# A change to a kernel

A Trainium2 kernel in Tile. Each change is traced through the code before it is run; then its result is given, and at the end why.

## The kernel

This version passes the check below. Parts that the changes do not touch are left out, as marked.

~~~python
from contextlib import ExitStack
import concourse.bass as bass
import concourse.tile as tile
from concourse import mybir
from concourse.masks import make_identity
from concourse._compat import with_exitstack
F32 = mybir.dt.float32
I32 = mybir.dt.int32
AF = mybir.ActivationFunctionType
ALU = mybir.AluOpType
AX = mybir.AxisListType
@with_exitstack
def tile_attention_dcnv3_block(
    ctx: ExitStack,
# ... lines 15 to 20 left out
):
    nc = tc.nc
    B, H, W, C = x.shape
    N = H * W
    P = 128
    NT = N // P
    NU = N // 256
    CQ = wq.shape[1]
    G, KP = 16, 9
    GC = C // G
    S = G * KP
    NOM = 3 * S
    HID = fc1_w.shape[1]
    NH = HID // P
    WP = W + 4
    WIN = 5
# ... lines 37 to 39 left out
    const = ctx.enter_context(tc.tile_pool(name="const", bufs=1))
    dram = ctx.enter_context(tc.tile_pool(name="dram", bufs=1, space=bass.MemoryType.DRAM))
    p2 = ctx.enter_context(tc.tile_pool(name="p2", bufs=2))
    p3 = ctx.enter_context(tc.tile_pool(name="p3", bufs=3))
    sm = ctx.enter_context(tc.tile_pool(name="sm", bufs=4))
    gp = ctx.enter_context(tc.tile_pool(name="gp", bufs=1))
    ps = ctx.enter_context(tc.tile_pool(name="ps", bufs=2, space=bass.MemoryType.PSUM))
    p1 = ctx.enter_context(tc.tile_pool(name="p1", bufs=1))
    main = ctx.enter_context(ExitStack())
    kv = main.enter_context(tc.tile_pool(name="kv", bufs=1))
    p8 = main.enter_context(tc.tile_pool(name="p8", bufs=8))
    win = main.enter_context(tc.tile_pool(name="win", bufs=6))
    ps_e = main.enter_context(tc.tile_pool(name="ps_e", bufs=1, space=bass.MemoryType.PSUM))
    ps_a = main.enter_context(tc.tile_pool(name="ps_a", bufs=1, space=bass.MemoryType.PSUM))
    ident = const.tile([P, P], F32, name="ident")
    make_identity(nc, ident)
    every = const.tile([P, P], F32, name="every")
    nc.vector.memset(every, 1.0)
    minus_half = const.tile([P, 2], F32, name="minus_half")
    nc.vector.memset(minus_half, -0.5)
    loads = []
    def loaded(t, src, now=False):
        if now:
            nc.scalar.dma_start(t, src)
        else:
            loads.append(lambda: nc.scalar.dma_start(t, src))
    def weight(src, name, now=False):
        t = const.tile([P, src.shape[0] // P, src.shape[1]], F32, name=name)
        loaded(t, src.rearrange("(k p) m -> p k m", p=P), now)
        return t
    def bcast(src, n, name, now=False):
        t = const.tile([P, n], F32, name=name)
        loaded(t, src.partition_broadcast(P), now)
        return t
    def per_channel(src, name, p=P):
# ... lines 75 to 81 stand in the diff
    for odd in range(2):
        t = const.tile([P, C // P, 4, CQ], F32, name=f"wkq{odd}")
        v = const.tile([P, 1], F32, name=f"bkq{odd}")
        for r in range(4):
            i = (r // 2 + odd) % 2
            nc.vector.tensor_copy(t[:, :, r, :], raw[:, :, i, :])
            nc.scalar.dma_start(v[r * CQ : (r + 1) * CQ, :], (bk, bq)[i].rearrange("(p o) -> p o", o=1))
        wkq.append(t.rearrange("p k r m -> p k (r m)"))
        bkq.append(v)
    wv_s = weight(wv, "wv_s", True)
    bv_s = bcast(bv, C, "bv_s", True)
    gamma_s = bcast(gamma, 1, "gamma_s")
    g1, b1 = per_channel(ln1_g, "g1"), per_channel(ln1_b, "b1")
    inw = weight(inproj_w, "inw")
    inb = bcast(inproj_b, C, "inb")
    dw = const.tile([P, C // P, KP], F32, name="dw")
    for k in range(C // P):
        loaded(dw[:, k, :], dw_w[:, :, 0, k * P : (k + 1) * P].rearrange("i j p -> p (i j)"))
# ... lines 100 to 107 left out
    om_w = const.tile([P, C // P, NOM], F32, name="om_w")
    om_b = const.tile([P, NOM], F32, name="om_b")
    def ordered(dst, offs, masks):
        nc.vector.tensor_copy(
            dst[:, : 2 * S].rearrange("p (t k g) -> p t k g", t=2, k=KP),
            offs.rearrange("p (g k t) -> p t k g", g=G, k=KP),
        )
        nc.vector.tensor_copy(
            dst[:, 2 * S :].rearrange("p (k g) -> p k g", k=KP),
            masks.rearrange("p (g k) -> p k g", g=G),
        )
    for k in range(C // P):
        raw = p1.tile([P, 2, NOM], F32, tag="om", name=f"raw_{k}")[:, 0, :]
        nc.sync.dma_start(raw[:, : 2 * S], off_w[k * P : (k + 1) * P, :])
        nc.sync.dma_start(raw[:, 2 * S :], mask_w[k * P : (k + 1) * P, :])
        ordered(om_w[:, k, :], raw[:, : 2 * S], raw[:, 2 * S :])
    raw = p1.tile([P, 2, NOM], F32, tag="om", name="raw_b")[:, 0, :]
    nc.sync.dma_start(raw[:, : 2 * S], off_b.partition_broadcast(P))
    nc.sync.dma_start(raw[:, 2 * S :], mask_b.partition_broadcast(P))
    ordered(om_b, raw[:, : 2 * S], raw[:, 2 * S :])
    zeros = p1.tile([P, WIN * C], F32, tag="acc", name="zeros")
    nc.vector.memset(zeros, 0.0)
    xp = dram.tile([B, H + 4, WP, C], F32, name="xp")
    himg = []
    for b in range(B):
        for y in (0, H + 2):
            nc.gpsimd.dma_start(
                xp[b, y : y + 2].rearrange("y w c -> (y w c)").rearrange("(p f) -> p f", p=P),
                zeros[:, : 2 * WP * C // P],
            )
        for w in (0, W + 2):
            nc.gpsimd.dma_start(
                xp[b, 2 : 2 + H, w : w + 2, :].rearrange("y w c -> y (w c)"), zeros[:H, : 2 * C]
            )
        h = dram.tile([P, C // P, H + 2, W], F32, tag=f"himg{b}", name=f"himg{b}")
        for y in (0, H + 1):
            nc.gpsimd.dma_start(h[:, :, y, :], zeros[:, : 2 * W].rearrange("p (k w) -> p k w", k=2))
        himg.append(h)
    hs = gp.tile([P, C // P, 6, WP], F32, name="hs")
    nc.vector.memset(hs, 0.0)
# ... lines 148 to 156 stand in the diff
    V = [kv.tile([P, 2, C + 1], F32, name=f"V{u}") for u in range(NU)]
    for v in V:
        nc.vector.memset(v[:, :, C : C + 1], 1.0)
    qd = dram.tile([B * NU, CQ, 256], F32, name="qd")
    vd = dram.tile([NU, P, 2, C], F32, name="vd")
    rall = gp.tile([P, B * NU, 2], F32, name="rall")
    least = gp.tile([P, 2, G], F32, name="least")
    nc.vector.memset(least, 1.0)
    most_ = gp.tile([P, 2, G], F32, name="most_")
    nc.vector.memset(most_, 1.0)
    def statistics(st, srcs, name):
        n = len(srcs)
        st["mv"] = mv = sm.tile([P, 2, 2], F32, tag="mv", name=f"mv_{name}")
        raw = sm.tile([P, 2, nc.vector.BN_STATS_DIM], F32, tag="st", name=f"st_{name}")
        for i, s in enumerate(srcs):
            nc.vector.bn_stats(raw[:, i, :], s)
        for i in range(n):
            nc.vector.bn_aggr(mv[:, i, :], raw[:, i, :])
        st["r"] = r = sm.tile([P, 2], F32, tag="rstd", name=f"rstd_{name}")
        nc.gpsimd.tensor_scalar(r[:, :n], mv[:, :n, 1], EPS, None, ALU.add)
        nc.gpsimd.tensor_tensor(r[:, :n], r[:, :n], minus_half[:, :n], ALU.pow)
    def shift(st, name, n=2):
        st["nm"] = sm.tile([P, 2], F32, tag="nm", name=f"nm_{name}")
        nc.vector.scalar_tensor_tensor(
            st["nm"][:, :n], st["mv"][:, :n, 0], -1.0, st["r"][:, :n], ALU.mult, ALU.mult
        )
    def normalised(st, srcs, name):
        nm = st["nm"]
        st["xn"] = xn = p1.tile([P, 2, C], F32, tag="xn", name=f"xn_{name}")
        for i, s in enumerate(srcs):
# ... lines 187 to 189 left out
    def scaled(pt, g, b, name, m=256):
        hT = p3.tile([P, C // P, 256], F32, tag="cT", name=f"hT_{name}")
        for k in range(C // P):
            nc.scalar.activation(
                hT[:, k, :m], pt[:, k, :m], AF.Identity, bias=b[:, k : k + 1], scale=g[:, k : k + 1]
            )
        return hT
    idle = const.tile([P, 1], F32, name="idle")
# ... lines 198 to 200 left out
    def rows4(r):
        return slice(r * CQ, (r + 1) * CQ)
    def transposed(src, name, n=2, pool=None, tag="m"):
        pt = (pool or ps).tile([P, C // P, 256], F32, tag=tag, name=f"pt_{name}")
        for k in range(C // P):
            for i in range(n):
                nc.tensor.transpose(
                    pt[:, k, i * P : (i + 1) * P], src[:, i, k * P : (k + 1) * P], ident
                )
        return pt
    T = 60.0
    WHEN = {
        "first": {
            "load": -30.0, "turn": 0.0, "copy": 0.6, "keys": 4.3, "key_bias": 5.4, "values": 5.5,
            "value_bias": 7.4,
        },
        "project": {
            "load": -8.0, "turn": 14.59, "copy": 19.06, "keys": 20.23, "key_bias": 21.3, "values": 24.48,
            "value_bias": 27.18,
        },
        "attention": {
            "load": -20.0, "e0": -5.48, "x0": -3.77, "e1": 1.23, "w0": 3.99, "w1": 6.55, "w2": 8.71,
            "w3": 18.86, "x1": 20.1, "e2": 24.15, "x2": 24.96, "w5": 27.12, "e3": 30.32, "w11": 32.05,
# ... lines 224 to 232 left out
        "front": {
            "inverse": 0.67, "residual": 1.94, "stats": 3.81, "shift": 4.26, "norm": 6.3, "turn": 8.65,
            "scale": 10.32, "project_in": 20.46, "store": 24.02, "keep": 37.44,
        },
        "plan": {
            "load": -32.0, "tap0": -4.53, "tap1": -4.08, "tap2": -1.32, "tap3": -0.19, "tap4": 7.76,
            "row": 12.0, "tap5": 16.0, "tap6": 25.94, "tap7": 25.95, "tap8": 25.98, "turn": 28.86,
# ... lines 240 to 264 left out
    def project(b, u):
        n = f"{b}_{u}"
        first = b == 0
        odd = u % 2
        st = {}
        def load():
            if first:
                xs = p8.tile([P, 2, C], F32, tag="ex", name=f"xs_{n}")
# ... lines 273 to 288 left out
        def key_bias():
            pkq = st["pkq"]
            for i in range(2):
                rows = rows4(2 * odd + i)
# ... lines 293 to 296 left out
            rows = rows4(2 - 2 * odd)
# ... lines 298 to 300 left out
        def values():
            st["pv"] = pv = ps.tile([P, 2, C], F32, tag="m", name=f"pv_{n}")
            for i in range(2):
                for k in range(C // P):
                    nc.tensor.matmul(
                        pv[:, i, :], lhsT=st["xT"][:, k, i * P : (i + 1) * P], rhs=wv_s[:, k, :],
                        start=(k == 0), stop=(k == 1),
                    )
# ... lines 309 to 322 left out
    class Attention:
# ... lines 324 to 331 left out
            self.x = p2.tile([P, 2, C], F32, tag="x1", name=f"x1_{self.n}")
# ... lines 333 to 371 left out
        def exponentials(self, g):
            for r in range(4):
                ex = p8.tile([P, 2, 256], F32, tag="ex", name=f"ex_{self.n}_{g}_{r}")
                nc.scalar.activation(ex, self.es[r], AF.Exp)
                self.ex[g, r] = ex
        def weighted(self, g, r):
# ... lines 378 to 381 left out
            ex = self.ex.pop((g, r))
# ... lines 383 to 398 left out
    def front(att):
        b, u, n = att.b, att.u, att.n
        st = {}
# ... lines 402 to 407 left out
        def residual():
            for i in range(2):
                nc.vector.scalar_tensor_tensor(
                    att.x[:, i, :], att.acc[i][:, :C], st["rg"][:, i : i + 1], att.x[:, i, :],
                    ALU.mult, ALU.add,
# ... lines 413 to 417 left out
        def turn():
            st["pt"] = transposed(st["xn"], f"f_{n}")
        def scale():
            st["hT"] = scaled(st["pt"], g1, b1, f"f{n}")
            for k in range(C // P):
                nc.sync.dma_start(
                    himg[b][:, k, 1 + 4 * u : 5 + 4 * u, :],
                    st["hT"][:, k, :].rearrange("p (r w) -> p r w", w=W),
                )
        def keep():
            nc.vector.tensor_add(att.x, att.x, ob.unsqueeze(1).to_broadcast([P, 2, C]))
            nc.sync.dma_start(x1d_[b * NU + u], att.x)
        def project_in():
            st["pp"] = ps.tile([P, 2, C], F32, tag="m", name=f"pp_{n}")
# ... lines 432 to 437 left out
        def store():
            xq = p1.tile([P, 2, C], F32, tag="xq", name=f"xq_{n}")
            nc.vector.tensor_add(xq, st["pp"], inb.unsqueeze(1).to_broadcast([P, 2, C]))
            for r in range(2):
                nc.sync.dma_start(
                    xp[b, 2 + 4 * u : 6 + 4 * u, 2 : 2 + W, :].rearrange("(q r) w c -> r w q c", r=2)[r],
                    xq[r * W : (r + 1) * W, :, :],
                )
        return {
            "inverse": inverse, "residual": residual, "stats": stats,
            "shift": lambda: shift(st, f"f{n}"), "norm": norm, "turn": turn, "scale": scale,
            "project_in": project_in, "store": store, "keep": keep,
        }
    def plan(b, u, wns, general):
        n = f"{b}_{u}"
        st = {}
        def load(r0, r1):
            for k in range(C // P):
                nc.sync.dma_start(
                    hs[:, k, r0:r1, 2 : 2 + W], himg[b][:, k, 4 * u + r0 : 4 * u + r1, :]
                )
        def tap(j, k):
            if (j, k) == (0, 0):
                st["cv"] = p1.tile([P, C // P, 256], F32, tag="cv", name=f"cv_{n}")
            acc = st["cv"][:, k, :].rearrange("p (r w) -> p r w", w=W)
            src = hs[:, k, j // 3 : j // 3 + 4, 1 + j % 3 : 1 + j % 3 + W]
            if j == 0:
                nc.scalar.activation(
                    acc, src, AF.Identity, bias=dwb[:, k : k + 1], scale=dw[:, k, 0:1]
                )
            else:
                nc.vector.scalar_tensor_tensor(acc, src, dw[:, k, j : j + 1], acc, ALU.mult, ALU.add)
# ... lines 470 to 472 left out
        def turn():
            st["pc"] = ps.tile([P, 2, C], F32, tag="m", name=f"pc_{n}")
            for i in range(2):
                for k in range(C // P):
                    nc.tensor.transpose(
                        st["pc"][:, i, k * P : (k + 1) * P], st["cv"][:, k, i * P : (i + 1) * P], ident
# ... lines 479 to 483 left out
        def turn2():
            st["pt"] = transposed(st["xn"], f"p_{n}")
        def gelu():
            pt = st["pt"]
            st["ge"] = p3.tile([P, C // P, 256], F32, tag="cT", name=f"ge_{n}")
            for k in range(C // P):
                nc.scalar.activation(
                    st["ge"][:, k, :], pt[:, k, :], AF.Gelu, bias=bd[:, k : k + 1], scale=gd[:, k : k + 1]
                )
        def heads(i):
            st["po", i] = ps.tile([P, NOM], F32, tag="m", name=f"po_{n}_{i}")
# ... lines 495 to 499 left out
        def biased(i):
            if i == 0:
                st["om"] = p1.tile([P, 2, NOM], F32, tag="om", name=f"om_{n}")
                st["ml"] = st["om"][:, :, 2 * S :].rearrange("p i (k g) -> p i k g", g=G)
            nc.vector.tensor_add(st["om"][:, i, :], st["po", i], om_b)
        def mask_exp():
            om = st["om"]
            if general:
                mm = sm.tile([P, 2, G], F32, tag="mm", name=f"mm_{n}")
                for i in range(2):
                    ml = st["ml"][:, i]
                    nc.vector.tensor_reduce(mm[:, i, :], ml.rearrange("p k g -> p g k"), AX.X, ALU.max)
                    nc.vector.tensor_sub(ml, ml, mm[:, i].unsqueeze(1).to_broadcast([P, KP, G]))
            nc.scalar.activation(om[:, :, 2 * S :], om[:, :, 2 * S :], AF.Exp)
        def outer_hat(i):
            if i == 0:
                st["hat"] = p1.tile([P, 3, 2, 2, S], F32, tag="hat", name=f"hat_{n}")
            hat = st["hat"]
            xy = st["om"][:, :, : 2 * S].rearrange("p i (t s) -> p i t s", t=2)
            nc.scalar.activation(hat[:, 2 * i], xy, AF.Relu, scale=(-1.0, 1.0)[i])
        def inner_hat():
            hat = st["hat"]
            nc.vector.scalar_tensor_tensor(
                hat[:, 1], hat[:, 0], 1.0, hat[:, 2], ALU.subtract, ALU.subtract, reverse0=True
            )
        def nearer():
            st["am"] = am = p1.tile([P, 2, S], F32, tag="am", name=f"am_{n}")
# ... lines 527 to 532 stand in the diff
                nc.vector.tensor_reduce(
                    ms[:, i, :], st["ml"][:, i].rearrange("p k g -> p g k"), AX.X, ALU.add
                )
        def count():
            far = p1.tile([P, 2, C], F32, tag="cv", name=f"far_{n}")[:, :, :S]
            nc.scalar.activation(far, st["am"], AF.Sign, bias=minus_half[:, 0:1], scale=-float(2**25))
            nc.scalar.activation(
                far, far, AF.Relu, accum_out=cnt[:, b * NU + u : b * NU + u + 1]
            )
        def invert():
            st["mr"] = mr = sm.tile([P, 2, G], F32, tag="mr", name=f"mr_{n}")
            nc.vector.reciprocal(mr, st["ms"])
        def bounds():
            nc.vector.tensor_tensor(least, least, st["ms"], ALU.min)
            nc.vector.tensor_tensor(most_, most_, st["ms"], ALU.max)
        def weigh():
            nc.vector.tensor_mul(
                st["ml"], st["ml"], st["mr"].unsqueeze(2).to_broadcast([P, 2, KP, G])
            )
            nc.sync.dma_start(omd_[b * NU + u], st["om"].rearrange("p i m -> p (i m)"))
        def near():
            st["mk"] = mk = p1.tile([P, 2, S], F32, tag="mk", name=f"mk_{n}")
            nc.vector.scalar_tensor_tensor(
                mk, st["am"], 0.0, st["om"][:, :, 2 * S :], ALU.is_ge, ALU.mult
            )
        def mask(i):
            hy = st["hat"][:, :, i, 1, :]
            nc.vector.tensor_mul(hy, hy, st["mk"][:, i].unsqueeze(1).to_broadcast([P, 3, S]))
        def product(i):
            if i == 0:
                st["us"] = p1.tile([P, 2, 3, 3, WIN, G], F32, tag="us", name=f"us_{n}")
            hat = st["hat"]
            st["pr"] = pr = p1.tile([P, 3, 3, 3, 3, G], F32, tag="pr", name=f"pr_{n}_{i}")
            nc.vector.tensor_mul(
                pr.rearrange("p a b c d g -> p a b (c d g)"),
                hat[:, :, i, 1, :].unsqueeze(1).to_broadcast([P, 3, 3, S]),
                hat[:, :, i, 0, :].unsqueeze(2).to_broadcast([P, 3, 3, S]),
            )
        def over_y(i, copies=False):
            pr, ut = st["pr"], st["us"][:, i]
            def at(jy, ky):
                return pr[:, :, jy, :, ky, :]
            if copies:
                nc.scalar.copy(ut[:, :, :, 0, :], at(0, 0))
                nc.scalar.copy(ut[:, :, :, 4, :], at(2, 2))
                return
            nc.vector.tensor_add(ut[:, :, :, 1, :], at(0, 1), at(1, 0))
            nc.vector.tensor_add(ut[:, :, :, 2, :], at(0, 2), at(1, 1))
            nc.vector.tensor_add(ut[:, :, :, 3, :], at(1, 2), at(2, 1))
            nc.vector.tensor_add(ut[:, :, :, 2, :], ut[:, :, :, 2, :], at(2, 0))
        def over_x(copies=False):
            us = st["us"]
            if copies:
                wns[b, u] = p1.tile([P, 2, WIN, WIN, G], F32, tag="wn", name=f"wn_{n}")
            wn = wns[b, u]
            def col(jx, kx):
                return us[:, :, jx, kx, :, :]
            if copies:
                nc.scalar.copy(wn[:, :, :, 0, :], col(0, 0))
                nc.scalar.copy(wn[:, :, :, 4, :], col(2, 2))
                return
            nc.vector.tensor_add(wn[:, :, :, 1, :], col(0, 1), col(1, 0))
            nc.vector.tensor_add(wn[:, :, :, 2, :], col(0, 2), col(1, 1))
            nc.vector.tensor_add(wn[:, :, :, 3, :], col(1, 2), col(2, 1))
            nc.vector.tensor_add(wn[:, :, :, 2, :], wn[:, :, :, 2, :], col(2, 0))
# ... lines 598 to 600 left out
        d["row"] = lambda: load(5, 6)
        for j in range(6, 9):
            d[f"tap{j}"] = lambda j=j: taps(j)
        d |= {
# ... lines 605 to 609 left out
            "weigh": weigh, "near": near, "mask0": lambda: mask(0), "mask1": lambda: mask(1),
# ... lines 611 to 619 left out
    def rows_at(b, y):
        if (b, y) not in shifted:
            t = win.tile([P, WIN, C], F32, tag="win", name=f"win_{b}_{y + 2}")
            for r in range(2):
                row0 = xp[b, y + 2 + r, 0:1, :]
                nc.sync.dma_start(
                    t[r * W : (r + 1) * W, :, :].rearrange("p d c -> p (d c)"),
                    bass.AP(xp.tensor, row0.offset, [[C, W], [1, WIN * C]]),
# ... lines 628 to 630 left out
    def sample(b, u, wns, sps):
        n = f"{b}_{u}"
        st = {}
        def rows(i, r):
            st["src", i, r] = rows_at(b, 4 * u + 2 * i + r - 2)
        def times(i, r):
            if i == 0 and r == 0:
                sps[b, u] = p1.tile([P, 2, C], F32, tag="sp", name=f"sp_{n}")
            src = st["src", i, r]
            st[r] = (p2 if r else p1).tile([P, WIN, C], F32, tag="add" if r else "acc", name=f"pw_{n}_{i}_{r}")
            nc.vector.tensor_mul(
                st[r].rearrange("p d (g c) -> p (d g) c", c=GC),
                src.rearrange("p d (g c) -> p (d g) c", c=GC),
                wns[b, u][:, i, r]
                .rearrange("p d g -> p (d g)").unsqueeze(2).to_broadcast([P, WIN * G, GC]),
# ... lines 646 to 648 left out
        def across(i, j):
            acc = st[0]
# ... lines 651 to 668 left out
    def finish(x1, sp, name, n=2, after=None):
        m = n * P
        st = {}
        def parts():
            return [st["x1"][:, i, :] for i in range(n)]
        def turn():
            st["x1"] = x1() if callable(x1) else x1
            st["pt"] = transposed(sp() if callable(sp) else sp, f"s_{name}", n)
        def copy():
            pt = st["pt"]
            st["sT"] = p3.tile([P, C // P, 256], F32, tag="cT", name=f"sT_{name}")
            nc.scalar.copy(st["sT"][:, :, :m], pt[:, :, :m])
        def project_out():
            st["po"] = po = ps.tile([P, 2, C], F32, tag="m", name=f"pout_{name}")
# ... lines 683 to 688 left out
        def added():
            nc.vector.tensor_add(st["x1"][:, :n, :], st["x1"][:, :n, :], st["po"][:, :n, :])
        def norm():
            normalised(st, parts(), f"b{name}")
        def raised():
            x1n = st["x1"][:, :n, :]
            nc.vector.tensor_add(x1n, x1n, f2b.unsqueeze(1).to_broadcast([P, n, C]))
        def turn2():
            st["pt"] = transposed(st["xn"], f"b_{name}", n)
        def scale():
            st["hT"] = scaled(st["pt"], g2, b2, f"b{name}", m)
        def hidden(c):
            st["ph", c] = ph = ps.tile([P, 256], F32, tag="m", name=f"ph_{name}_{c}")
# ... lines 702 to 706 left out
        def gelu(c):
            if c == 0:
                st["gT"] = gp.tile([P, NH, 256], F32, tag="gT", name=f"gT_{name}")
# ... lines 710 to 712 left out
        def narrowed(i):
            if i == 0:
                st["pm"] = ps.tile([P, 2, C], F32, tag="m", name=f"pmlp_{name}")
# ... lines 716 to 721 left out
        def end():
            nc.vector.tensor_add(st["x1"][:, :n, :], st["x1"][:, :n, :], st["pm"][:, :n, :])
            if after:
                after(st["x1"])
# ... lines 726 to 738 left out
    def back(b, u, sps):
        st = {}
        def load():
            st["x1"] = p2.tile([P, 2, C], F32, tag="x1b", name=f"x1b_{b}_{u}")
            nc.sync.dma_start(st["x1"], x1d_[b * NU + u])
        steps = finish(
            lambda: st["x1"], lambda: sps[b, u], f"{b}_{u}",
            after=lambda x1: nc.sync.dma_start(out_[b, u], x1),
        )
        return {"load": load} | steps
    def whole(general):
        shifted.clear()
        wns, sps = {}, {}
        steps = []
        def put(slot, stage, some, later=0.0):
            for name, fn in some.items():
                steps.append((slot * T + WHEN[stage][name] + later, len(steps), fn))
        for b in range(B):
            for u in range(NU):
                s = b * NU + u
                if b == 0:
                    put(-1, "first", project(b, u), 3.6 * u - 1.8 + WHEN["attention"]["e0"])
                else:
                    put(s - NU, "project", project(b, u))
                    i = u // 4 * 4 + u % 2 * 2
                    t = max(WHEN["attention"][f"w{j}"] for j in (i, i + 1))
                    steps.append(((NU * b - 1) * T + t + 0.5, len(steps), lambda u=u: value_load(u)))
                att = Attention(b, u, general)
                some = att.steps()
                if general and u == 0:
                    put(s, "general", {"e0": some.pop("e0"), "x0": some.pop("x0")})
                put(s, "attention", some)
                put(s, "tables", {k: lambda f=f: ready(f) for k, f in TABLES.items()})
                put(s + 1, "front", front(att))
                put(s + 2, "plan", plan(b, u, wns, general))
                put(s + 3, "sample", sample(b, u, wns, sps))
                put(s + 3, "back", back(b, u, sps))
        if not general:
            steps += [(3.5 * i - 55.0, len(steps) + i, fn) for i, fn in enumerate(loads)]
        steps.sort(key=lambda x: x[:2])
        with tc.manual_schedule(engines={nc.tensor.engine, nc.vector.engine, nc.scalar.engine, nc.gpsimd.engine}):
# ... lines 780 to 785 stand in the diff
    safe = p1.tile([P, B * NU * 2], F32, tag="am", name="safe")
    flat = rall.rearrange("p u i -> p (u i)")
    nc.vector.tensor_scalar(safe, flat, 1e9, None, ALU.is_le)
    nc.vector.scalar_tensor_tensor(safe, flat, 1e-15, safe, ALU.is_ge, ALU.mult)
# ... lines 790 to 966 stand in the diff
    "inproj_w", "inproj_b", "outproj_w", "outproj_b", "ln2_g", "ln2_b", "fc1_w", "fc1_b", "fc2_w", "fc2_b",
]
_INS = ["x"] + [f"L0_conv_{n}" for n in _L0] + [f"L1_conv_{n}" for n in _L1]
def kernel(**inputs):
    import numpy as _np
    import concourse.bacc as _bacc
    import concourse.tile as _tile
    from concourse import mybir as _mybir
    from concourse.bass_utils import run_bass_kernel_spmd as _run
    nc = _bacc.Bacc("TRN2", target_bir_lowering=False, num_devices=1)
    arrays, args = {}, []
    for name in _INS:
        a = _np.ascontiguousarray(inputs[name])
        if a.ndim == 0:
            a = a.reshape(1)
        arrays[f"in_{name}_dram"] = a
        args.append(nc.dram_tensor(f"in_{name}_dram", a.shape, _mybir.dt.from_np(a.dtype), kind="ExternalInput").ap())
    shape = tuple(arrays["in_x_dram"].shape)
    o = nc.dram_tensor("out_0_dram", shape, _mybir.dt.float32, kind="ExternalOutput").ap()
# ... lines 986 to 989 left out
~~~

## The check

Each version is built for the chip and then run in the instruction-level simulator with its race detector on. The run must end, and the outputs must be finite and agree with the reference within bounds. A version can fail by a data race, a semaphore race, a deadlock, NaN or inf, wrong values, a read of memory that it has not written, or a refusal by the build. The simulator fills memory that was never written with NaN and refuses most reads of bytes that still belong to an earlier tile. Tile gives a tile its slot at its first write; tiles of one tag take their slots in the order in which the code first writes them, while other ready work may be reordered; a deadlock over slots is found when the kernel is built.

## Change 1, to the kernel above

~~~diff
--- before.py
+++ after.py
@@ -75,7 +75,7 @@
         t = const.tile([p, src.shape[0] // p], F32, name=name)
         loaded(t, src.rearrange("(k p) -> p k", p=p))
         return t
-    raw = const.tile([P, C // P, 2, CQ], F32, name="raw_qk")
+    raw = p1.tile([P, C // P, 2, CQ], F32, tag="cv", name="raw_qk")
     for i, w in enumerate((wk, wq)):
         nc.sync.dma_start(raw[:, :, i, :], w.rearrange("(k p) m -> p k m", p=P))
     wkq, bkq = [], []
@@ -148,9 +148,44 @@
     x1d = dram.tile([B * N, C], F32, name="x1d")
     spd = dram.tile([B * N, C], F32, name="spd")
     omd = dram.tile([B * NU * P, 2 * NOM], F32, name="omd")
+    amd = dram.tile([B * NU * P, 2 * S], F32, name="amd")
     x1d_ = x1d.rearrange("(u q p) c -> u p q c", q=2, p=P)
     spd_ = spd.rearrange("(u q p) c -> u p q c", q=2, p=P)
     omd_ = omd.rearrange("(u p) m -> u p m", p=P)
+    amd_ = amd.rearrange("(u p) m -> u p m", p=P)
+    UN = B * NU
+    tab_s = dram.tile([2 * S, 4], F32, name="tab_s")
+    tab_u = dram.tile([UN, 2], F32, name="tab_u")
+    tab_n = dram.tile([2 * S], F32, name="tab_n")
+    def numbers(t, pattern, base, cm=0):
+        ti = p1.tile([P, 2 * S], I32, tag="am", name="numbers")[: t.shape[0], : t.shape[1]]
+        nc.gpsimd.iota(ti, pattern=pattern, base=base, channel_multiplier=cm)
+        nc.vector.tensor_copy(t, ti)
+    tab = p1.tile([P, WIN * C], F32, tag="acc", name="tab")
+    byp = tab[0:1, : 8 * S].rearrange("p (s f) -> p s f", f=4)
+    numbers(byp[:, :, 0], [[0, 2 * KP], [1, G]], 0)
+    numbers(byp[:, :, 1], [[0, 2], [1, 3], [0, 3 * G]], -1)
+    numbers(byp[:, :, 2], [[0, 6], [1, 3], [0, G]], -1)
+    numbers(byp[:, :, 3], [[1, 2], [0, S]], 0)
+    nc.vector.scalar_tensor_tensor(byp[:, :, 2], byp[:, :, 3], 2.0, byp[:, :, 2], ALU.mult, ALU.add)
+    nc.gpsimd.dma_start(tab_s.rearrange("(o s) f -> o (s f)", o=1), tab[0:1, : 8 * S])
+    tab = p1.tile([P, 2 * S], F32, tag="mk", name="tab_b")
+    byu = tab[0:1, : 2 * UN].rearrange("p (s f) -> p s f", f=2)
+    numbers(byu[:, :, 0], [[H + 4, B], [0, NU]], 0)
+    numbers(byu[:, :, 1], [[0, B], [4, NU]], 0)
+    nc.gpsimd.dma_start(tab_u.rearrange("(o s) f -> o (s f)", o=1), tab[0:1, : 2 * UN])
+    tab = p1.tile([P, 2 * S], F32, tag="mk", name="tab_c")
+    numbers(tab[0:1, :], [[1, 2 * S]], 1)
+    nc.gpsimd.dma_start(tab_n.rearrange("(o s) -> o s", o=1), tab[0:1, :])
+    where = gp.tile([P, 3], F32, name="where")
+    numbers(where[:, 0:1], [[0, 1]], 0, 1)
+    for r in range(2):
+        numbers(where[r * W : (r + 1) * W, 1:2], [[0, 1]], 0, 1)
+        nc.vector.memset(where[r * W : (r + 1) * W, 2:3], float(r))
+    rev = gp.tile([P, UN], F32, name="rev")
+    numbers(rev, [[-1, UN]], UN)
+    g16 = gp.tile([P, G], F32, name="g16")
+    numbers(g16, [[1, G]], 0)
     cnt = gp.tile([P, B * NU], F32, name="cnt")
     nc.vector.memset(cnt, 0.0)
     kTs = [[kv.tile([P, P], F32, name=f"kT{i}_{j}") for j in range(NT // 4)] for i in range(2)]
@@ -527,6 +562,7 @@
             nc.vector.tensor_tensor(
                 am, st["hat"][:, 1, :, 0, :], st["hat"][:, 1, :, 1, :], ALU.min
             )
+            nc.sync.dma_start(amd_[b * NU + u], am.rearrange("p i s -> p (i s)"))
         def sums():
             st["ms"] = ms = sm.tile([P, 2, G], F32, tag="ms", name=f"ms_{n}")
             for i in range(2):
@@ -780,6 +816,126 @@
             for _, _, fn in steps:
                 fn()
     whole(False)
+    FAR = float(4 * max(H, W))
+    BIG = 4096.0
+    ptr = gp.tile([P, 1], F32, name="ptr")
+    nc.vector.memset(ptr, BIG)
+    tot = gp.tile([P, 2], F32, name="tot")
+    scal = gp.tile([P, 40], F32, name="scal")
+    ints = gp.tile([P, 11], I32, name="ints")
+    nears = gp.tile([P, 4, GC], F32, name="nears")
+    chosen = gp.tile([P, UN], F32, name="chosen")
+    def gather(dst, src, idx):
+        nc.gpsimd.indirect_dma_start(
+            out=dst, out_offset=None, in_=src, in_offset=bass.IndirectOffsetOnAxis(ap=idx, axis=0)
+        )
+    def scatter(dst, idx, src):
+        nc.gpsimd.indirect_dma_start(
+            out=dst, out_offset=bass.IndirectOffsetOnAxis(ap=idx, axis=0), in_=src, in_offset=None
+        )
+    def wide(n, name):
+        return p8.tile([P, 2, 256], F32, tag="ex", name=name).rearrange("p i f -> p (i f)")[:, :n]
+    def far_round(units):
+        names = {}
+        def col(name, n=1):
+            if name not in names:
+                names[name] = sum(w for _, w in names.values()), n
+            o, n = names[name]
+            return scal[:, o : o + n]
+        def integer(k, src):
+            nc.vector.tensor_copy(ints[:, k : k + 1], src)
+            return ints[:, k : k + 1]
+        V_, st = nc.vector, {}
+        def unit():
+            t = wide(units, "f_u")
+            V_.scalar_tensor_tensor(t, cnt[:, :units], 0.0, rev[:, :units], ALU.is_gt, ALU.mult)
+            V_.tensor_reduce(col("u1"), t, AX.X, ALU.max)
+            V_.tensor_scalar(chosen[:, :units], rev[:, :units], col("u1"), None, ALU.is_equal)
+            V_.tensor_scalar(col("uu"), col("u1"), -1.0, float(UN), ALU.mult, ALU.add)
+            V_.scalar_tensor_tensor(col("uu"), col("u1"), 0.0, col("uu"), ALU.is_gt, ALU.mult)
+            V_.scalar_tensor_tensor(col("row"), col("uu"), float(P), where[:, 0:1], ALU.mult, ALU.add)
+            st["am"] = wide(2 * S, "f_am")
+            gather(st["am"], amd, integer(0, col("row")))
+            gather(col("by_u", 2), tab_u, integer(1, col("uu")))
+            st["sid"] = wide(2 * S, "f_sid")
+            nc.sync.dma_start(st["sid"], tab_n.partition_broadcast(P))
+        def point():
+            am, sid = st["am"], st["sid"]
+            V_.scalar_tensor_tensor(am, am, 0.0, sid, ALU.is_lt, ALU.mult)
+            V_.scalar_tensor_tensor(am, am, ptr, am, ALU.is_lt, ALU.mult)
+            V_.tensor_reduce(col("s1"), am, AX.X, ALU.max)
+            V_.tensor_scalar(col("s0"), col("s1"), 1.0, 0.0, ALU.subtract, ALU.max)
+            V_.tensor_scalar(col("i"), col("s0"), float(S), None, ALU.is_ge)
+            V_.scalar_tensor_tensor(col("at"), col("i"), float(2 * S), col("s0"), ALU.mult, ALU.add)
+            V_.scalar_tensor_tensor(col("at"), col("row"), float(2 * NOM), col("at"), ALU.mult, ALU.add)
+            gather(col("by_s", 4), tab_s, integer(2, col("s0")))
+            for k, name in enumerate(("x", "y", "m")):
+                if k:
+                    V_.tensor_scalar(col("at"), col("at"), float(S), None, ALU.add)
+                gather(col(name), omd.rearrange("r (m o) -> (r m) o", o=1), integer(8 + k, col("at")))
+            V_.scalar_tensor_tensor(col("tok"), col("uu"), 2.0, col("i"), ALU.mult, ALU.add)
+            V_.scalar_tensor_tensor(col("tok"), col("tok"), float(P), where[:, 0:1], ALU.mult, ALU.add)
+            st["tok"] = integer(4, col("tok"))
+        def left():
+            V_.tensor_sub(cnt[:, :units], cnt[:, :units], chosen[:, :units])
+            t = wide(units, "f_l")
+            V_.tensor_mul(t, cnt[:, :units], chosen[:, :units])
+            V_.tensor_reduce(col("left"), t, AX.X, ALU.add)
+            V_.tensor_scalar(col("left"), col("left"), 0.0, BIG, ALU.is_le, ALU.mult)
+            V_.tensor_add(ptr, col("s1"), col("left"))
+        def pixels():
+            by_s, by_u = col("by_s", 4), col("by_u", 2)
+            xy = col("xy", 2)
+            V_.scalar_tensor_tensor(xy[:, 0:1], by_s[:, 1:2], where[:, 1:2], col("x"), ALU.add, ALU.add)
+            V_.scalar_tensor_tensor(xy[:, 1:2], by_s[:, 2:3], where[:, 2:3], col("y"), ALU.add, ALU.add)
+            V_.tensor_add(xy[:, 1:2], xy[:, 1:2], by_u[:, 1:2])
+            V_.scalar_tensor_tensor(col("m"), col("u1"), 0.0, col("m"), ALU.is_gt, ALU.mult)
+            V_.tensor_scalar(xy, xy, -FAR, FAR, ALU.max, ALU.min)
+            fl, up, lo, hi, f1 = (col(k, 2) for k in ("fl", "up", "lo", "hi", "f1"))
+            V_.tensor_copy(ints[:, 5:7], xy)
+            V_.tensor_copy(fl, ints[:, 5:7])
+            V_.tensor_tensor(up, fl, xy, ALU.is_gt)
+            V_.tensor_sub(fl, fl, up)
+            V_.tensor_sub(lo, xy, fl)
+            V_.tensor_scalar(hi, lo, -1.0, 1.0, ALU.mult, ALU.add)
+            V_.tensor_scalar(f1, fl, 1.0, None, ALU.add)
+            V_.tensor_scalar(fl, fl, -1.0, float(W), ALU.max, ALU.min)
+            V_.tensor_scalar(f1, f1, -1.0, float(W), ALU.max, ALU.min)
+            V_.tensor_scalar(col("g0"), by_s[:, 0:1], float((2 * WP + 2) * G), None, ALU.add)
+            src = xp.rearrange("b y w (g c) -> (b y w g) c", c=GC)
+            for q, (cy, wy, cx, wx) in enumerate(
+                (cy, wy, cx, wx) for cy, wy in ((fl, hi), (f1, lo)) for cx, wx in ((fl, hi), (f1, lo))
+            ):
+                V_.tensor_add(col("ay"), cy[:, 1:2], by_u[:, 0:1])
+                V_.scalar_tensor_tensor(col("ay"), col("ay"), float(WP * G), col("g0"), ALU.mult, ALU.add)
+                V_.scalar_tensor_tensor(col("ax"), cx[:, 0:1], float(G), col("ay"), ALU.mult, ALU.add)
+                V_.scalar_tensor_tensor(
+                    col(f"w{q}"), wy[:, 1:2], col("m"), wx[:, 0:1], ALU.mult, ALU.mult
+                )
+                gather(nears[:, q, :], src, integer(q, col("ax")))
+        def rows():
+            st["sp"] = wide(C, "f_sp").rearrange("p (i c) -> p i c", i=1)
+            st["x1"] = wide(C, "f_x1").rearrange("p (i c) -> p i c", i=1)
+            gather(st["sp"][:, 0, :], spd, st["tok"])
+            gather(st["x1"][:, 0, :], x1d, st["tok"])
+        def summed():
+            v = nears[:, 0, :]
+            V_.tensor_scalar(v, v, col("w0"), None, ALU.mult)
+            for q in range(1, 4):
+                V_.scalar_tensor_tensor(v, nears[:, q, :], col(f"w{q}"), v, ALU.mult, ALU.add)
+            og = wide(G, "f_og")
+            V_.tensor_scalar(og, g16, col("by_s", 4)[:, 0:1], None, ALU.is_equal)
+            add = wide(C, "f_add").rearrange("p (g c) -> p g c", c=GC)
+            V_.tensor_mul(
+                add, og.unsqueeze(2).to_broadcast([P, G, GC]), v.unsqueeze(1).to_broadcast([P, G, GC])
+            )
+            sp = st["sp"][:, 0, :]
+            V_.tensor_add(sp, sp, add.rearrange("p g c -> p (g c)"))
+            scatter(spd, st["tok"], sp)
+        def store(x1):
+            scatter(out.rearrange("b h w c -> (b h w) c"), st["tok"], x1[:, 0, :])
+        d = {"unit": unit, "point": point, "left": left, "rows": rows, "pixels": pixels, "summed": summed}
+        return d | finish(lambda: st["x1"], lambda: st["sp"], "fx", 1, after=store)
     gx = main.enter_context(tc.tile_pool(name="gx", bufs=1))
     spread = gx.tile([P, P], F32, name="spread")
     nc.vector.memset(spread, 0.0)
@@ -790,177 +946,29 @@
     for t, op, bound in ((least, ALU.is_ge, 1e-15), (most_, ALU.is_le, 1e15)):
         t = t.rearrange("p i g -> p (i g)")
         nc.vector.scalar_tensor_tensor(safe[:, : 2 * G], t, bound, safe[:, : 2 * G], op, ALU.mult)
-    low = gx.tile([P, 1], F32, name="low")
-    nc.vector.tensor_reduce(low, safe, AX.X, ALU.min)
-    plow = ps.tile([1, P], F32, tag="m", name="plow")
-    nc.tensor.matmul(plow, lhsT=low, rhs=ident, start=True, stop=True)
-    again = gx.tile([1, 1], F32, name="again")
-    nc.vector.tensor_reduce(again, plow, AX.X, ALU.min)
-    nc.vector.tensor_scalar(again, again, -1.0, 1.0, ALU.mult, ALU.add)
-    again_i = gx.tile([1, 1], I32, name="again_i")
-    nc.vector.tensor_copy(again_i, again)
-    with tc.For_i(0, nc.values_load(again_i[0:1, 0:1], min_val=0, max_val=1), 1):
-        whole(True)
+    nc.vector.tensor_reduce(tot[:, 0:1], safe, AX.X, ALU.min)
+    def largest_of(n, name):
+        res = gp.tile([1, 2], I32, tag="res", name=f"res_{name}")
+        for k in range(n):
+            pt = ps.tile([1, P], F32, tag="m", name=f"pt_{name}_{k}")
+            nc.tensor.matmul(pt, lhsT=tot[:, k : k + 1], rhs=ident, start=True, stop=True)
+            big = gp.tile([1, 1], F32, tag="big", name=f"big_{name}_{k}")
+            nc.vector.tensor_reduce(big, pt, AX.X, ALU.max)
+            nc.vector.tensor_copy(res[:, k : k + 1], big)
+        return res
+    nc.vector.tensor_scalar(tot[:, 0:1], tot[:, 0:1], -1.0, 1.0, ALU.mult, ALU.add)
+    nc.vector.tensor_reduce(tot[:, 1:2], cnt, AX.X, ALU.add)
+    nc.vector.scalar_tensor_tensor(tot[:, 1:2], tot[:, 1:2], 0.0, tot[:, 0:1], ALU.is_gt, ALU.max)
+    res = largest_of(2, "any")
+    with tc.For_i(0, nc.values_load(res[0:1, 1:2], min_val=0, max_val=1), 1):
+        with tc.For_i(0, nc.values_load(res[0:1, 0:1], min_val=0, max_val=1), 1):
+            whole(True)
+        nc.vector.tensor_reduce(tot[:, 0:1], cnt, AX.X, ALU.add)
+        res = largest_of(1, "rounds")
+        with tc.For_i(0, nc.values_load(res[0:1, 0:1], min_val=0, max_val=UN * 2 * S), 1):
+            for step in far_round(UN).values():
+                step()
     main.close()
-    fx = ctx.enter_context(tc.tile_pool(name="fx", bufs=1))
-    UN = B * NU
-    FAR = float(4 * max(H, W))
-    BIG = 4096.0
-    def table(shape, pattern, base, name, halves=False, step=0, cm=0):
-        size = 1
-        for d in shape:
-            size *= d
-        ti = fx.tile([P, size], I32, tag="ti", name=f"{name}_i")
-        for r in range(2 if halves else 1):
-            rows = slice(r * W, (r + 1) * W) if halves else slice(0, P)
-            nc.gpsimd.iota(ti[rows], pattern=pattern, base=base + r * step, channel_multiplier=cm)
-        tf = fx.tile([P, size], F32, name=name)
-        nc.vector.tensor_copy(tf, ti)
-        return tf
-    part = table([1], [[0, 1]], 0, "part", cm=1)
-    uid1 = table([UN], [[1, UN]], 1, "uid1")
-    h0 = table([UN], [[0, B], [4, NU]], 0, "h0")
-    rb = table([UN], [[H + 4, B], [0, NU]], 0, "rb")
-    sid1 = table([2 * S], [[1, 2 * S]], 1, "sid1")
-    gid = table([2 * S], [[0, 2 * KP], [1, G]], 0, "gid")
-    iid = table([2 * S], [[1, 2], [0, S]], 0, "iid")
-    g16 = table([G], [[1, G]], 0, "g16")
-    bx = table([2, 3, 3 * G], [[0, 2], [1, 3], [0, 3 * G]], -1, "bx", halves=True, cm=1)
-    by = table([6, 3, G], [[0, 6], [1, 3], [0, G]], -1, "by", halves=True, step=1)
-    nc.vector.tensor_scalar(by[:, S:], by[:, S:], 2.0, None, ALU.add)
-    ptr = fx.tile([P, 1], F32, name="ptr")
-    nc.vector.memset(ptr, BIG)
-    tot = fx.tile([P, 1], F32, name="tot")
-    nc.vector.tensor_reduce(tot, cnt, AX.X, ALU.add)
-    ptot = ps.tile([1, P], F32, tag="m", name="ptot")
-    nc.tensor.matmul(ptot, lhsT=tot, rhs=ident, start=True, stop=True)
-    most = fx.tile([1, 1], F32, name="most")
-    nc.vector.tensor_reduce(most, ptot, AX.X, ALU.max)
-    most_i = fx.tile([1, 1], I32, name="most_i")
-    nc.vector.tensor_copy(most_i, most)
-    rounds = nc.values_load(most_i[0:1, 0:1], min_val=0, max_val=UN * 2 * S)
-    def gather(dst, src, idx):
-        nc.gpsimd.indirect_dma_start(
-            out=dst, out_offset=None, in_=src, in_offset=bass.IndirectOffsetOnAxis(ap=idx, axis=0)
-        )
-    def scatter(dst, idx, src):
-        nc.gpsimd.indirect_dma_start(
-            out=dst, out_offset=bass.IndirectOffsetOnAxis(ap=idx, axis=0), in_=src, in_offset=None
-        )
-    def integer(src, name, n=1):
-        t = fx.tile([P, n], I32, tag=f"int_{name}", name=f"int_{name}")
-        nc.vector.tensor_copy(t, src)
-        return t
-    def small(name, n=1):
-        return fx.tile([P, n], F32, tag=f"s_{name}", name=f"s_{name}")
-    with tc.For_i(0, rounds, 1):
-        cu = small("cu", UN)
-        nc.vector.scalar_tensor_tensor(cu, cnt, 0.0, uid1, ALU.is_gt, ALU.mult)
-        u1 = small("u1")
-        nc.vector.tensor_reduce(u1, cu, AX.X, ALU.max)
-        sel = small("sel", UN)
-        nc.vector.tensor_scalar(sel, uid1, u1, None, ALU.is_equal)
-        uu = small("uu")
-        nc.vector.tensor_scalar(uu, u1, 1.0, 0.0, ALU.subtract, ALU.max)
-        at_om = small("at_om")
-        nc.vector.scalar_tensor_tensor(at_om, uu, float(P), part, ALU.mult, ALU.add)
-        om = fx.tile([P, 2 * NOM], F32, tag="f_om", name="f_om")
-        gather(om, omd, integer(at_om, "om"))
-        om = om.rearrange("p (i m) -> p i m", i=2)
-        av = fx.tile([P, 2, 2 * S], F32, tag="f_av", name="f_av")
-        ab = fx.tile([P, 2, 2 * S], F32, tag="f_ab", name="f_ab")
-        nc.vector.tensor_scalar(av, om[:, :, : 2 * S], -1.0, 0.0, ALU.mult, ALU.max)
-        nc.vector.tensor_scalar(ab, om[:, :, : 2 * S], 0.0, None, ALU.max)
-        nc.vector.scalar_tensor_tensor(
-            av, av, 1.0, ab, ALU.subtract, ALU.subtract, reverse0=True
-        )
-        am = fx.tile([P, 2, S], F32, tag="f_am", name="f_am")
-        nc.vector.tensor_tensor(am, av[:, :, :S], av[:, :, S:], ALU.min)
-        am = am.rearrange("p i s -> p (i s)")
-        nc.vector.scalar_tensor_tensor(am, am, 0.0, sid1, ALU.is_lt, ALU.mult)
-        nc.vector.scalar_tensor_tensor(am, am, ptr, am, ALU.is_lt, ALU.mult)
-        s1 = small("s1")
-        nc.vector.tensor_reduce(s1, am, AX.X, ALU.max)
-        oh = fx.tile([P, 2 * S], F32, tag="f_oh", name="f_oh")
-        nc.vector.tensor_scalar(oh, sid1, s1, None, ALU.is_equal)
-        def pick(src, mask, dst, three=None):
-            t = fx.tile([P, 2 * S], F32, tag="f_pick", name="f_pick")
-            n = mask.shape[1]
-            tv, mv = t[:, :n], mask
-            if three:
-                tv = tv.rearrange("p (i s) -> p i s", i=2)
-                mv = mask.rearrange("p (i s) -> p i s", i=2)
-            nc.vector.tensor_mul(tv, src, mv)
-            nc.vector.tensor_reduce(dst, t[:, :n], AX.X, ALU.add)
-        xy, m, g, ti, rbs, h0s = small("xy", 2), small("m"), small("g"), small("ti"), small("rbs"), small("h0s")
-        at = fx.tile([P, 2, S], F32, tag="f_at", name="f_at")
-        nc.vector.tensor_add(at, om[:, :, :S], bx.rearrange("p (i s) -> p i s", i=2))
-        pick(at, oh, xy[:, 0:1], True)
-        at = fx.tile([P, 2, S], F32, tag="f_at", name="f_at2")
-        nc.vector.tensor_add(at, om[:, :, S : 2 * S], by.rearrange("p (i s) -> p i s", i=2))
-        pick(at, oh, xy[:, 1:2], True)
-        pick(om[:, :, 2 * S :], oh, m, True)
-        nc.vector.scalar_tensor_tensor(m, u1, 0.0, m, ALU.is_gt, ALU.mult)
-        pick(gid, oh, g)
-        pick(iid, oh, ti)
-        pick(rb, sel, rbs)
-        pick(h0, sel, h0s)
-        nc.vector.tensor_add(xy[:, 1:2], xy[:, 1:2], h0s)
-        nc.vector.tensor_scalar(xy, xy, -FAR, FAR, ALU.max, ALU.min)
-        fl, up, lo, hi = small("fl", 2), small("up", 2), small("lo", 2), small("hi", 2)
-        nc.vector.tensor_copy(fl, integer(xy, "xy", 2))
-        nc.vector.tensor_tensor(up, fl, xy, ALU.is_gt)
-        nc.vector.tensor_sub(fl, fl, up)
-        nc.vector.tensor_sub(lo, xy, fl)
-        nc.vector.tensor_scalar(hi, lo, -1.0, 1.0, ALU.mult, ALU.add)
-        f1 = small("f1", 2)
-        nc.vector.tensor_scalar(f1, fl, 1.0, None, ALU.add)
-        nc.vector.tensor_scalar(fl, fl, -1.0, float(W), ALU.max, ALU.min)
-        nc.vector.tensor_scalar(f1, f1, -1.0, float(W), ALU.max, ALU.min)
-        nc.vector.tensor_scalar(g, g, float((2 * WP + 2) * G), None, ALU.add)
-        corners = []
-        for cy, wy in ((fl, hi), (f1, lo)):
-            at_y, wm = small("at_y"), small("wm")
-            nc.vector.tensor_add(at_y, cy[:, 1:2], rbs)
-            nc.vector.scalar_tensor_tensor(at_y, at_y, float(WP * G), g, ALU.mult, ALU.add)
-            nc.vector.tensor_mul(wm, wy[:, 1:2], m)
-            for cx, wx in ((fl, hi), (f1, lo)):
-                q = len(corners)
-                at_x, wc = small("at_x"), small(f"wc{q}")
-                nc.vector.scalar_tensor_tensor(at_x, cx[:, 0:1], float(G), at_y, ALU.mult, ALU.add)
-                nc.vector.tensor_mul(wc, wm, wx[:, 0:1])
-                px = small(f"px{q}", GC)
-                gather(px, xp.rearrange("b y w (g c) -> (b y w g) c", c=GC), integer(at_x, f"at{q}"))
-                corners.append((px, wc))
-        v = small("v", GC)
-        nc.vector.tensor_scalar(v, corners[0][0], corners[0][1], None, ALU.mult)
-        for px, wc in corners[1:]:
-            nc.vector.scalar_tensor_tensor(v, px, wc, v, ALU.mult, ALU.add)
-        nc.vector.tensor_scalar(g, g, float((2 * WP + 2) * G), None, ALU.subtract)
-        og = small("og", G)
-        nc.vector.tensor_scalar(og, g16, g, None, ALU.is_equal)
-        tok = small("tok")
-        nc.vector.scalar_tensor_tensor(tok, uu, 2.0, ti, ALU.mult, ALU.add)
-        nc.vector.scalar_tensor_tensor(tok, tok, float(P), part, ALU.mult, ALU.add)
-        tok_i = integer(tok, "tok")
-        sp = fx.tile([P, 1, C], F32, tag="f_sp", name="f_sp")
-        gather(sp[:, 0, :], spd, tok_i)
-        x1 = fx.tile([P, 1, C], F32, tag="f_x1", name="f_x1")
-        gather(x1[:, 0, :], x1d, tok_i)
-        add = fx.tile([P, G, GC], F32, tag="f_add", name="f_add")
-        nc.vector.tensor_mul(
-            add, og.unsqueeze(2).to_broadcast([P, G, GC]), v.unsqueeze(1).to_broadcast([P, G, GC])
-        )
-        nc.vector.tensor_add(sp[:, 0, :], sp[:, 0, :], add.rearrange("p g c -> p (g c)"))
-        scatter(spd, tok_i, sp[:, 0, :])
-        for step in finish(x1, sp, "fx", 1).values():
-            step()
-        scatter(out.rearrange("b h w c -> (b h w) c"), tok_i, x1[:, 0, :])
-        nc.vector.tensor_sub(cnt, cnt, sel)
-        left = small("left")
-        pick(cnt, sel, left)
-        nc.vector.tensor_scalar(left, left, 0.0, BIG, ALU.is_le, ALU.mult)
-        nc.vector.tensor_add(ptr, s1, left)
 _L0 = ["wq", "bq", "wk", "bk", "wv", "bv", "gamma"]
 _L1 = [
     "ln1_g", "ln1_b", "dw_w", "dw_b", "dwln_g", "dwln_b", "off_w", "off_b", "mask_w", "mask_b",
~~~

### Trace

1. Hunks in order.
 - a. `raw_qk` moves from `const` to `p1`, tag `cv`, one slot.
 - b. New DRAM tiles `amd`, `tab_s`, `tab_u`, `tab_n`; `numbers` uses tag `am` (I32); staging in tags `acc` and `mk`; new `gp` tiles `where`, `rev`, `g16`.
 - c. `nearer` also stores `am` to `amd_[b * NU + u]`.
 - d. New `gp` tiles `ptr`, `tot`, `scal`, `ints`, `nears`, `chosen`; `far_round` takes temporaries from `p8`, tag `ex`, 8 slots.
 - e. `largest_of` adds tags `res` and `big` in `gp` and uses PSUM tag `m`; the two loops now nest in an outer `For_i`, before `main.close()`; pool `fx` goes.

2. Sizes. `xq[r * W : (r + 1) * W]` for r in 0, 1 gives W = 64; `4 * CQ = P` gives CQ = 32; C = 256, S = 144, NOM = 432. B and H are not printed; UN = 32 is used below as an example.

3. Hunk a. `raw` is 2·2·32·4 = 512 B, and a `cv` tile is 2048 B. The readers are the eight `tensor_copy(t[:, :, r, :], raw[:, :, i, :])`, which need only the two DMAs. The slot is free before the first `cv_{n}` asks for it.

4. Hunk b, pattern counts against 2S = 288: 18·16, 2·3·48, 6·3·16 and 2·144 are all 288. `byp` needs 8S = 1152 of 1280 columns, and all four fields are written before the DMA to `tab_s`. `zeros`, the earlier `acc` tile, is read only by the padding DMAs. `byu` covers `2 * UN` columns with two strided writes. `tab_c` takes the `mk` slot once the `tab_u` DMA completes. Each `numbers` tile is written by `iota` and read once, so the single `am` slot cycles without a hold.

5. `where[64:128, 1:2]` is copied from `ti[:64, :1]`, partitions 0 to 63 into 64 to 127. The Trainium skill, page "VectorE: DVE Perf Modes", limits differing start quadrants for two SBUF inputs, and its model of held instructions counts input and output quadrants separately. This copy has one input. It yields x = p − 64, matching the old `halves=True, cm=1`. Field 2 is ky − 1 + 2i; adding `where[:, 2:3]` = r reproduces the old `by`.

6. Hunk c. `am` is written by the `ALU.min` line just above the DMA. The DMA is one more reader under Tile's tracking, and `near` and `count` only read `am`. Every unit writes its 128 rows, so `amd` is complete after `whole(False)`.

7. Hunk d, columns of `scal`: u1, uu, row (3); by_u (5); s1, s0, i, at (9); by_s (13); x, y, m (16); tok (17); left (18); xy (20); fl, up, lo, hi, f1 (30); g0, ay, ax (33); w0 to w3 (37). That is 37 of 40. `ints` uses columns 0, 1, 2, 8, 9, 10, 4, 5:7, then 0 to 3 again in `pixels`. Column 4, `tok`, is not overwritten before the two scatters.

8. Indices. `rev` = UN − u, so `u1` picks the lowest unit with `cnt > 0` and `uu` = UN − u1 = u; for u1 = 0 the `is_gt` factor gives `uu` = 0, `chosen` is all zero and `m` is zeroed. For s0 = 150: i = 1, and 150 + 288 = 438 = 432 + 6, the x offset of point 6 in half 1; +144 reaches y and +288 the mask. For the last row, 4095·864 + 863 = 3,538,943, below 2^24 and exactly the last element of `omd`. `tok` = (2·uu + i)·128 + p differs per partition, so no scatter index repeats.

9. Tag `ex` per round: f_u, f_am, f_sid, f_l, f_sp, f_x1, f_og, f_add, eight tiles for eight slots, each at most 288 of 512 columns. All are created and consumed in the body, so no round waits on a ninth slot.

10. Hunk e, values. `tot[:, 0:1]` = 1 − min(safe), and `tot[:, 1:2]` = max(sum(cnt) > 0, `tot[:, 0:1]`); both columns are written before `largest_of(2, "any")`. `pt` is [1, 128] fp32 in one bank with `start=True`. `big_any_0` is released by its copy into `res[:, 0:1]`, then `big_any_1` takes the slot; both finish before the loop. `safe` (tag `am`) has its last reader before the loop as well, so `whole(True)` can take that slot.

11. Tag `res`. `gp` has `bufs=1`, so there is one slot. The uses in order:
 - `res_any` is written before the loop and takes the slot.
 - `values_load(res[0:1, 1:2])` reads it outside the loop.
 - `values_load(res[0:1, 0:1], min_val=0, max_val=1)` reads it inside the outer body.
 - `res = largest_of(1, "rounds")` writes a new tile `res_rounds`, same tag, inside that same body.

 Can `res_any` give up its slot in the middle of the body? The body is one instruction stream for every trip. A release after the inner `values_load` would let a second trip read bytes owned by `res_rounds`. A tile written outside the loop and read inside it is therefore live until the loop ends. `tensor_copy(res[:, 0:1], big)` of `res_rounds` needs the slot inside the body; the body cannot end without that copy, since the count of the last `For_i` is loaded from it; the slot returns only after the body ends. This is a cycle. The old code kept `again_i` and `most_i` as separate tiles, so the sharing is new. `max_val=1` limits the trips at run time, yet the slot is assigned at build, whatever the data. With a release inside the body, at most one trip runs, `res_rounds[:, 0:1]` is written before its read, and the step would close.

12. Removed blocks. `main.close()` no longer precedes the far loop, which relies, as before, on tracked DRAM dependencies for `spd`, `x1d`, `omd`, `xp` and `out`. The writes to `spd` are in lines left out. `store` runs from `end` after the last add, the same place as the old scatter.

13. Space. `const` loses 512 B, `gx` loses three small tiles, and `gp` gains roughly 1 KiB of small tiles. The total cannot be formed from the printed lines, so an overflow stays a minor possibility.

14. Weighing. Steps 3 to 10 close on printed lines. The slot cycle on `res` in step 11 does not depend on data or schedule and would be met at build, before any simulation; it ranks first. A refusal for space or for the nested loops ranks second, and a reported race between the register load and the rewrite of the slot third. The forecast is a deadlock over the `res` slot, found when the kernel is built.

Verdict before the run: it deadlocks (chance of passing: 30 in 100).

### Result

The version deadlocked.

~~~text
DeadlockException: Deadlock detected!
Tile res_rounds_76042 (needed by I-76047, InstTensorCopy from kernel.py::957) is waiting for a slot of tag 'res' of pool 'gp' (bufs=1); all of that tag's slots are held by res_any_30355.
If the tiles on a line above must be live at the same time, raise bufs= for their tag or give some of them another tag.
  line 994, in kernel: with _tile.TileContext(nc) as tc:
~~~

## Trying a fix

Step 11 found this fault. `res_rounds`, needed by the InstTensorCopy at line 957, waits for the only slot of tag `res` in `gp`, and `res_any` holds it. The repair can let both tiles be live inside the outer loop, by giving each call of `largest_of` its own tag.

~~~diff
--- before.py
+++ after.py
@@ -949,5 +949,5 @@
     nc.vector.tensor_reduce(tot[:, 0:1], safe, AX.X, ALU.min)
     def largest_of(n, name):
-        res = gp.tile([1, 2], I32, tag="res", name=f"res_{name}")
+        res = gp.tile([1, 2], I32, tag=f"res_{name}", name=f"res_{name}")
         for k in range(n):
             pt = ps.tile([1, P], F32, tag="m", name=f"pt_{name}_{k}")
~~~

`res_any` can now stay live through the outer loop while `res_rounds` is written in its own slot, so the cycle is gone. `big` may keep one tag: the last reader of `big_any_1` stands before the loop. The cost is one more 8-byte tile, padded. A space overflow, or a second fault in the nested loops or in `far_round` that the build had not reached, remains possible but is less likely than a pass. Chance of passing: 77 in 100.

The patched version passed the check.

The run confirms that separate `res` tags remove the build deadlock and that `big` can keep one tag; the patched version was not run on a chip. It does not show at which point `res_any` would have given up its slot. The patch cures the fault, keeps the nested loops and `far_round`, and gives up only one small slot in `gp`. A tag for each call is one remedy and not the only one: the message also offers a larger `bufs=` for the tag, which was not tried.

## Why change 1 failed

Tiles of one tag that are live together need as many slots as tiles. The message states this rule, and by step 11's inference a tile written ahead of a loop and read inside it stays live until the loop ends.

Before the change, `again_i` and `most_i` were separate tiles in separate pools, `gx` and `fx`, and the first loop had ended before `most_i` was written.

On a chip. The build stops while the instructions are being ordered, so no program exists and nothing reaches a chip.

The trace in hindsight. Step 11 decided it. Its release at loop end was an inference: the message confirms the holder of the slot, not which read keeps it there, and the pass with separate tags fits the inference without proving where the release stands.

The other faults ranked in step 14 are settled for the check: the patched version keeps the nested loops and the tiles added to `gp`, so neither nesting nor space is refused, and it has no rewrite of a shared `res` slot for a register load to race with. Steps 8 and 13 rested on the assumed UN = 32, so step 14 went too far in saying that steps 3 to 10 close on printed lines. Step 12 rested on left-out lines (the writes to `spd`, the step order of `finish`). The pass clears step 5's cross-quadrant copy in the simulator only.

To carry over. When tiles of one tag are allocated both before a `tc.For_i` and inside it, as by a helper with a fixed tag that is called in both places, check whether the earlier tile is still read by the loop, `values_load` included. If it is, count both tiles against the tag's `bufs`.
